# A change to a kernel

A Trainium2 kernel in Tile for eight cores. Each change is traced through the code before it is run; then its result is given, and at the end why.

## The reference

~~~python
import numpy as np
import jax
import jax.numpy as jnp
def _softmax(x, axis=-1):
    return jax.nn.softmax(x, axis=axis)
def _gelu(x):
    return jax.nn.gelu(x, approximate=True)
def _silu(x):
    return jax.nn.silu(x)
def _sigmoid(x):
    return jax.nn.sigmoid(x)
def _layernorm(x, axis=-1, eps=1e-05):
    m = jnp.mean(x, axis=axis, keepdims=True)
    v = jnp.var(x, axis=axis, keepdims=True)
    return (x - m) / jnp.sqrt(v + eps)
def _scatter_add(tgt, idx, src, axis=0):
    return tgt.at[idx].add(src)
def _segment_sum(src, seg, n):
    return jax.ops.segment_sum(src, seg, n)
kernel_name = 'mk_macaron_d1_jaxref_r4_6ec191'
def setup_float32(seed: int=0):
    np.random.seed(seed)
    _w = jnp.asarray
    def _L0_attn_setup():
        import jax, jax.numpy as jnp
        import numpy as np
        import math
        D_MODEL = 256
        NUM_HEADS = 16
        HEAD_DIM = D_MODEL // NUM_HEADS
        key = jax.random.key(0)
        k_x, k_qkv, k_o = jax.random.split(key, 3)
        B, S = (2, 512)
        x = jax.random.normal(k_x, (B, S, D_MODEL), dtype=jnp.float32)
        sigma_qkv = math.sqrt(2.0 / (D_MODEL + 3 * D_MODEL))
        w_qkv = jax.random.truncated_normal(k_qkv, -3.0, 3.0, (3 * D_MODEL, D_MODEL), dtype=jnp.float32) * sigma_qkv
        sigma_o = math.sqrt(2.0 / (D_MODEL + D_MODEL))
        w_out = jax.random.truncated_normal(k_o, -3.0, 3.0, (D_MODEL, D_MODEL), dtype=jnp.float32) * sigma_o
        return {'x': x, 'w_qkv': w_qkv, 'w_out': w_out}
    _L0_attn_in = _L0_attn_setup()
    def _L0_ffn_setup():
        import jax, jax.numpy as jnp
        import numpy as np
        K = 2
        key = jax.random.key(0)
        ks = jax.random.split(key, 9)
        B, S, D, O, E = (4, 256, 256, 256, 8)
        sc = 0.02
        return {'x': jax.random.normal(ks[0], (B, S, D), dtype=jnp.float32), 'gate_w': jax.random.normal(ks[1], (D, E), dtype=jnp.float32) * sc, 'gate_b': jax.random.normal(ks[2], (E,), dtype=jnp.float32) * sc, 'w1': jax.random.normal(ks[3], (E, D, O), dtype=jnp.float32) * sc, 'b1': jax.random.normal(ks[4], (E, O), dtype=jnp.float32) * sc, 'w2': jax.random.normal(ks[5], (E, O, O), dtype=jnp.float32) * sc, 'b2': jax.random.normal(ks[6], (E, O), dtype=jnp.float32) * sc, 'w3': jax.random.normal(ks[7], (E, O, O), dtype=jnp.float32) * sc, 'b3': jax.random.normal(ks[8], (E, O), dtype=jnp.float32) * sc}
    _L0_ffn_in = _L0_ffn_setup()
    _d = {'L0_attn_x': _L0_attn_in['x'], 'L0_attn_w_qkv': _L0_attn_in['w_qkv'], 'L0_attn_w_out': _L0_attn_in['w_out'], 'L0_ffn_gate_w': _L0_ffn_in['gate_w'], 'L0_ffn_gate_b': _L0_ffn_in['gate_b'], 'L0_ffn_w1': _L0_ffn_in['w1'], 'L0_ffn_b1': _L0_ffn_in['b1'], 'L0_ffn_w2': _L0_ffn_in['w2'], 'L0_ffn_b2': _L0_ffn_in['b2'], 'L0_ffn_w3': _L0_ffn_in['w3'], 'L0_ffn_b3': _L0_ffn_in['b3']}
    _x0 = _d['L0_attn_x']
    _d['L0_attn_x'] = jax.random.normal(jax.random.fold_in(jax.random.key(0), 1), (1, 4096, 256), dtype=_x0.dtype)
    del _x0
    return _d
def reference_float32(L0_attn_x, L0_attn_w_qkv, L0_attn_w_out, L0_ffn_gate_w, L0_ffn_gate_b, L0_ffn_w1, L0_ffn_b1, L0_ffn_w2, L0_ffn_b2, L0_ffn_w3, L0_ffn_b3):
    def _L0_attn_ref(x, w_qkv, w_out):
        import jax, jax.numpy as jnp
        import numpy as np
        import math
        D_MODEL = 256
        NUM_HEADS = 16
        HEAD_DIM = D_MODEL // NUM_HEADS
        B, S, _ = x.shape
        qkv = jnp.einsum('bsi,oi->bso', x, w_qkv)
        q, k, v = jnp.split(qkv, 3, axis=-1)
        def to_heads(t):
            return t.reshape(B, S, NUM_HEADS, HEAD_DIM).transpose(0, 2, 1, 3)
        q, k, v = (to_heads(q), to_heads(k), to_heads(v))
        scale = 1.0 / math.sqrt(HEAD_DIM)
        logits = jnp.einsum('bhsd,bhtd->bhst', q, k) * scale
        mask = jnp.tril(jnp.ones((S, S), dtype=bool))
        neg_inf = jnp.finfo(jnp.float32).min
        logits = jnp.where(mask, logits, neg_inf)
        probs = jax.nn.softmax(logits, axis=-1)
        probs = probs * mask.astype(probs.dtype)
        out = jnp.einsum('bhst,bhtd->bhsd', probs, v)
        out = out.transpose(0, 2, 1, 3).reshape(B, S, D_MODEL)
        return jnp.einsum('bsi,oi->bso', out, w_out)
    def _L0_ffn_ref(x, gate_w, gate_b, w1, b1, w2, b2, w3, b3):
        import jax, jax.numpy as jnp
        import numpy as np
        K = 2
        E = gate_w.shape[-1]
        logits = jnp.einsum('bsd,de->bse', x, gate_w) + gate_b
        probs = jax.nn.softmax(logits, axis=1)
        vals, idx = jax.lax.top_k(probs, K)
        h = jax.nn.relu(jnp.einsum('bsd,edo->ebso', x, w1) + b1[:, None, None, :])
        h = jax.nn.relu(jnp.einsum('ebso,eop->ebsp', h, w2) + b2[:, None, None, :])
        y = jax.nn.relu(jnp.einsum('ebso,eop->ebsp', h, w3) + b3[:, None, None, :])
        onehot = jax.nn.one_hot(idx, E, dtype=x.dtype)
        w_tok = jnp.einsum('bske,bsk->bse', onehot, vals)
        ind = onehot.max(axis=2)
        v = jnp.einsum('ebso,bse->eo', y, w_tok)
        out = jnp.einsum('bse,eo->bso', ind, v)
        return out
    x = L0_attn_x
    x = x + 0.5 * _L0_ffn_ref(_layernorm(x, axis=-1), L0_ffn_gate_w, L0_ffn_gate_b, L0_ffn_w1, L0_ffn_b1, L0_ffn_w2, L0_ffn_b2, L0_ffn_w3, L0_ffn_b3)
    x = x + _L0_attn_ref(_layernorm(x, axis=-1), L0_attn_w_qkv, L0_attn_w_out)
    x = x + 0.5 * _L0_ffn_ref(_layernorm(x, axis=-1), L0_ffn_gate_w, L0_ffn_gate_b, L0_ffn_w1, L0_ffn_b1, L0_ffn_w2, L0_ffn_b2, L0_ffn_w3, L0_ffn_b3)
    return x
_drawn_inputs = setup_float32
def setup_float32(seed=0):
    import zlib
    import numpy as np
    out = dict(_drawn_inputs(seed))
    spreads = {}
    factors = {'L0_ffn_gate_w': 8.0,
     'L0_ffn_gate_b': 8.0,
     'L0_ffn_w1': 8.0,
     'L0_ffn_b1': 8.0,
     'L0_ffn_w2': 8.0,
     'L0_ffn_b2': 8.0,
     'L0_ffn_w3': 8.0,
     'L0_ffn_b3': 8.0}
    for name, (base, spread) in spreads.items():
        noise = np.random.default_rng([zlib.crc32(name.encode()), seed]).standard_normal(out[name].shape)
        drawn = base * np.exp(spread * noise) if base else spread * noise
        out[name] = jnp.asarray(drawn.astype(out[name].dtype))
    for name, factor in factors.items():
        out[name] = (out[name] * factor).astype(out[name].dtype)
    return out
def setup_inputs():
    return {k: jnp.asarray(v).astype(jnp.bfloat16) for k, v in setup_float32(0).items()}
def reference(**inputs):
    out = reference_float32(**{k: v.astype(jnp.float32) for k, v in inputs.items()})
    return jax.tree.map(lambda v: v.astype(jnp.bfloat16), out)
~~~

## The kernel

This version passes the check below. Parts that the changes do not touch are left out, as marked.

~~~python
from contextlib import ExitStack
from concourse import mybir
import concourse.bass as bass
BF = mybir.dt.bfloat16
F = mybir.dt.float32
U32 = mybir.dt.uint32
ACT = mybir.ActivationFunctionType
ALU = mybir.AluOpType
AX = mybir.AxisListType
ENG = mybir.EngineType
G = [list(range(8))]
EPS = 1e-5
THR = 3.5
MS = {ENG.PE, ENG.Activation, ENG.DVE}
def input_shard_spec():
    return {}
def kernel(tc, ins, outs):
    nc = tc.nc
    out = outs[0]
    ins = {n: t[tuple([slice(None)] * len(t.shape))] for n, t in ins.items()}
    x = ins["L0_attn_x"]
    wq, wo = ins["L0_attn_w_qkv"], ins["L0_attn_w_out"]
    def exchange(*items):
        with tc.collective(replica_groups=G, shared_outs=[d for d, _, _, _ in items], sems=len(items)) as cc:
            incs = [cc.remote_dma_broadcast_einops(d, s, remote_sem=sem, **{mode: pat}) for (d, s, mode, pat), sem in zip(items, cc.sems)]
            for (d, _, _, _), sem, inc in zip(items, cc.sems, incs):
                cc.wait_inc(sem, inc, acquire=[d])
    with tc.sbuf_pool(name="const", bufs=1) as cp, tc.sbuf_pool(name="work", bufs=2) as wp:
        PS = {}
        def open_psum(**sizes):
            PS["stack"] = ExitStack()
            for n, k in sizes.items():
                PS[n] = PS["stack"].enter_context(tc.psum_pool(name="ps" + n, bufs=k, reuse_waits="tile"))
        def close_psum():
            PS.pop("stack").close()
        open_psum(L=3, O=1, M=1)
        def L(shape, dt=F):
            return PS["L"].tile(shape, dt, name="lg", tag="lg")
        def M(shape, dt=F):
            return PS["M"].tile(shape, dt, name="mm", tag="mm")
        cache = {}
        def C(shape, dt, name):
            if name not in cache:
                cache[name] = cp.tile(shape, dt, name=name)
            return cache[name]
        pid = nc.scalar.partition_id()
        xb = cp.tile([128, 4, 256], BF, name="xb")
        xv = x[0].rearrange("(c r p) d -> p r c d", r=8, p=128)
        nc.scalar.dma_start(out=xb[:], in_=xv[:, bass.ds(pid, 1), :, :].rearrange("p r c d -> p (r c) d"))
        w = cp.tile([128, 8, 3, 2, 256], BF, name="w")
        bnat = cp.tile([128, 3, 256], BF, name="bnat")
        nc.vector.memset(bnat[:].bitcast(U32), 0)
        gwb = cp.tile([128, 2, 8], BF, name="gwb")
        b3bc = cp.tile([128, 8, 256], BF, name="b3bc")
        gbb = cp.tile([8, 1], BF, name="gbb")
        for i in range(3):
            nc.sync.dma_start(out=bnat[:8, i, :], in_=ins["L0_ffn_b%d" % (i + 1)])
        wqn = cp.tile([128, 6, 256], BF, name="wqn")
        won = cp.tile([128, 2, 256], BF, name="won")
# ... lines 60 to 71 left out
        identf = cp.tile([128, 128], F, name="identf")
        nc.gpsimd.memset(identf[:], 0.0)
        nc.gpsimd.affine_select(out=identf[:], in_=identf[:], pattern=[[-1, 128]], compare_op=ALU.not_equal, fill=1.0, base=0, channel_multiplier=1)
        ident = cp.tile([128, 128], BF, name="ident")
        mhalf = cp.tile([128, 4], F, name="mhalf")
        epst = cp.tile([128, 1], F, name="epst")
        ones = cp.tile([128, 128], BF, name="ones")
        zeros = cp.tile([128, 384], BF, name="zeros")
        ones8f = cp.tile([8, 128], F, name="ones8f")
# ... lines 81 to 86 left out
        blk = cp.tile([128, 128], BF, name="blk")
# ... lines 88 to 91 left out
        oneh = cp.tile([128, 8, 128], BF, name="oneh")
        nc.gpsimd.tensor_copy(out=oneh[:], in_=identf[:, :8].unsqueeze(2).to_broadcast([128, 8, 128]))
        cap = cp.tile([128, 128], BF, name="cap")
        nc.gpsimd.memset(cap[:], 3.0e38)
        nc.gpsimd.affine_select(out=cap[:], in_=cap[:], pattern=[[1, 128]], compare_op=ALU.is_ge, fill=0.0, base=0, channel_multiplier=-1)
        gbf = cp.tile([8, 1], F, name="gbf")
        bT = cp.tile([128, 3, 2, 8], F, name="bT")
        x1 = cp.tile([128, 4, 256], F, name="x1")
        x2 = cp.tile([128, 4, 256], F, name="x2")
        x2b = cp.tile([128, 4, 256], BF, name="x2b")
        hTb = cp.tile([128, 2, 512], BF, name="hTb")
        hTl = cp.tile([128, 2, 512], BF, name="hTl")
        y = cp.tile([128, 4, 8, 256], BF, name="y")
        lt = cp.tile([128, 4, 8], F, name="lt")
        lT = cp.tile([8, 512], F, name="lT")
        x2all = cp.tile([128, 4, 8, 256], BF, name="x2all")
        wqT = cp.tile([128, 2, 2, 2, 128], BF, name="wqT")
        wvT = cp.tile([128, 2, 256], BF, name="wvT")
        woT = cp.tile([128, 2, 256], BF, name="woT")
        QK, V = [], []
        for c in range(4):
            QK.append(cp.tile([128, 2, 8, 128], BF, name="QK%d" % c))
            V.append(cp.tile([128, 8, 48], BF, name="V%d" % c))
# ... lines 115 to 117 left out
        Os = [cp.tile([128, 8, 32], BF, name="Os%d" % c) for c in range(4)]
        at = [cp.tile([128, 8, 32], BF, name="at%d" % c) for c in range(4)]
        stat1 = cp.tile([8, 1, 2], F, name="stat1")
        stat2 = cp.tile([8, 4, 2], F, name="stat2")
        safe = cp.tile([1, 1], mybir.dt.int32, name="safe")
        h32 = cp.tile([128, 4, 256], F, name="h32")
        for t in (C([128, 4, 128], BF, "indT1"), C([128, 256], BF, "vh1"), C([128, 256], BF, "vh2"), C([128, 4, 8, 128], BF, "iall")):
            nc.gpsimd.memset(t[:].bitcast(U32), 0)
        def act_copy(o, i):
            nc.scalar.activation(out=o, in_=i, func=ACT.Copy)
        def dve_copy(o, i):
            nc.vector.tensor_copy(out=o, in_=i)
        def warm(k, n="M"):
            p = M([128, 384]) if n == "M" else PS[n].tile([128, 384], F, name="ov")
            for _ in range(k):
                nc.tensor.matmul(p[:], lhsT=zeros[:, :128], rhs=zeros[:], start=True, stop=True)
        def ln_mv(srcs):
            n = len(srcs)
            st = wp.tile([128, 4, 6], F, name="st", bufs=4)
            mv = wp.tile([128, 4, 2], F, name="mv", bufs=4)
            for t in range(n):
                nc.vector.bn_stats(out=st[:, t, :], in_=srcs[t])
            for t in range(n):
                nc.vector.bn_aggr(out=mv[:, t, :], in_=st[:, t, :])
            return mv
        def ln_rs(mv, n, on_pool):
            rs = wp.tile([128, 4], F, name="rs", bufs=4)
            if on_pool:
                nc.gpsimd.tensor_scalar(out=rs[:, :n], in0=mv[:, :n, 1], scalar1=EPS, scalar2=None, op0=ALU.add)
                nc.gpsimd.tensor_tensor(out=rs[:, :n], in0=rs[:, :n], in1=mhalf[:, :n], op=ALU.pow)
            else:
                lv = wp.tile([128, 4], F, name="lv", bufs=4)
                nc.scalar.activation(out=lv[:, :n], in_=mv[:, :n, 1], func=ACT.Ln, bias=epst[:])
                nc.scalar.activation(out=rs[:, :n], in_=lv[:, :n], func=ACT.Exp, scale=-0.5)
            return rs
        def ln_apply(dst, src, mv, rs, t):
            nc.vector.tensor_scalar(out=dst, in0=src, scalar1=mv[:, t, 0:1], scalar2=rs[:, t : t + 1], op0=ALU.subtract, op1=ALU.mult)
        def mlp(t0, nt, split):
# ... lines 156 to 158 left out
            def l12(e, layer):
                fused = split and nt == 1 and layer == 1 and e >= 6
                def mm(p, half=None):
                    src = hTb[:, :, c0 : c0 + n] if layer == 0 else hs[e, 0][:]
                    if half is not None:
# ... lines 164 to 168 left out
                    for m in range(2):
                        if fused:
                            nc.tensor.matmul(p[:, m * n : (m + 1) * n], lhsT=bnat[:, layer, m * 128 : (m + 1) * 128], rhs=oneh[:, e, :n], start=True, stop=False)
                        for k in range(2):
                            nc.tensor.matmul(p[:, m * n : (m + 1) * n], lhsT=w[:, e, layer, k, m * 128 : (m + 1) * 128], rhs=src[:, k, :], start=k == 0 and not fused, stop=k == 1)
                def ev(p):
                    h = wp.tile([128, 2, n], BF, name="h%d" % layer, tag="h%d_%d" % (layer, n), bufs=3)
                    if fused:
                        nc.scalar.activation(out=h[:].rearrange("p m t -> p (m t)"), in_=p[:, : 2 * n], func=ACT.Relu)
                    for m in range(0 if fused else 2):
                        bias = bT[:, layer, m, e : e + 1]
                        src = p[:, m * n : (m + 1) * n]
                        if split and not (layer == 1 and e in dve2):
                            nc.scalar.activation(out=h[:, m, :], in_=src, func=ACT.Relu, bias=bias)
                        else:
                            nc.vector.tensor_scalar(out=h[:, m, :], in0=src, scalar1=bias, scalar2=0.0, op0=ALU.add, op1=ALU.max)
                    hs[e, layer] = h
                return layer, e, mm, ev
            def l3(e, ts):
                def mm(p):
                    h = hs[e, 1]
                    for t in ts:
                        for k in range(2):
                            nc.tensor.matmul(p[:, (t - ts[0]) * 256 : (t - ts[0] + 1) * 256], lhsT=h[:, k, t * 128 : (t + 1) * 128], rhs=w[:, e, 2, k, :], start=k == 0, stop=k == 1)
                def ev(p):
                    for t in ts[::2]:
                        tt = min(2, nt - t)
                        nc.vector.scalar_tensor_tensor(out=y[:, t0 + t : t0 + t + tt, e, :], in0=p[:, (t - ts[0]) * 256 : (t - ts[0] + tt) * 256].rearrange("p (t o) -> p t o", t=tt), scalar=-1.0, in1=b3bc[:, e, :].unsqueeze(1).to_broadcast([128, tt, 256]), op0=ALU.mult, op1=ALU.min)
                return 2 if ts[-1] == nt - 1 else 3, e, mm, ev
            steps = []
            for s in range(10):
                if s < 8:
                    steps.append(l12(s, 0))
                if 1 <= s < 9:
                    steps.append(l12(s - 1, 1))
                if s == 9 and nt == 4:
                    steps += [l3(7, (0, 1)), l3(7, (2, 3))]
                elif s >= 2:
                    steps.append(l3(s - 2, range(nt)))
            return steps
        def run_mlp(steps, ps, cols):
            for layer, e, mm, ev in steps:
                p = ps([128, cols])
                mm(p)
                ev(p)
                yield layer, e
        def tr_mm(p, hsrc):
            for k in range(2):
                nc.tensor.transpose(p[:, k, :], hsrc[:, k * 128 : (k + 1) * 128], identf[:])
        def tr_lo(p, c):
            sl = slice(c * 128, (c + 1) * 128)
            nc.vector.tensor_tensor(out=hTl[:, :, sl], in0=p, in1=hTb[:, :, sl], op=ALU.subtract)
        def tr_hl(ps, hsrc, c, act):
            p = ps([128, 2, 128])[:]
            tr_mm(p, hsrc)
            (act_copy if act else dve_copy)(hTb[:, :, c * 128 : (c + 1) * 128], p)
            tr_lo(p, c)
        def gate1(ps, c0, n):
            p = ps([128, 512])
            i = 0
            for hh in (hTb, hTl):
                for k in range(2):
                    nc.tensor.matmul(p[:8, :n], lhsT=gwb[:, k, :], rhs=hh[:, k, c0 : c0 + n], start=i == 0, stop=i == 3)
                    i += 1
            nc.vector.tensor_scalar(out=lT[:, c0 : c0 + n], in0=p[:8, :n], scalar1=gbf[:], scalar2=None, op0=ALU.add)
        def gate2(ps, t0, nt):
            p = ps([128, 4, 8])
            for t in range(nt):
                nc.tensor.transpose(p[:, t, :], lT[:, (t0 + t) * 128 : (t0 + t + 1) * 128], identf[:8, :8])
            dve_copy(lt[:, t0 : t0 + nt, :], p[:, :nt, :])
        def stats(stat, c0, n):
            nm = wp.tile([8, 1], F, name="nm")
            ex = wp.tile([8, 512], F, name="ex", bufs=1)
            nc.vector.reduce_max(out=stat[:, 0:1], in_=lT[:, c0 : c0 + n], axis=AX.X)
            nc.vector.tensor_scalar(out=nm[:], in0=stat[:, 0:1], scalar1=-1.0, scalar2=None, op0=ALU.mult)
            nc.scalar.activation(out=ex[:, :n], in_=lT[:, c0 : c0 + n], func=ACT.Exp, bias=nm[:], accum_out=stat[:, 1:2])
        def send_stats(stat, ns, which):
            allst = C([8, 8, 2 * ns], F, "allst%d" % which)
            exchange((allst[:], stat[:].rearrange("p c f -> p (c f)"), "repeat", "R p f -> S p R f"))
            return allst
        def route(ps, which, allst, ns, box):
            av = allst[:].rearrange("p r (c f) -> p (r c) f", f=2)
            mz = wp.tile([8, 2], F, name="mz")
            nmg = wp.tile([8, 1], F, name="nmg")
            ew = wp.tile([8, 8 * ns], F, name="ew")
            nc.vector.reduce_max(out=mz[:, 0:1], in_=av[:, :, 0], axis=AX.X)
            nc.vector.tensor_scalar(out=nmg[:], in0=mz[:, 0:1], scalar1=-1.0, scalar2=None, op0=ALU.mult)
            nc.scalar.activation(out=ew[:], in_=av[:, :, 0], func=ACT.Exp, bias=nmg[:])
            dgm = wp.tile([8, 8], F, name="dgm")
            nc.vector.tensor_scalar(out=dgm[:], in0=identf[:8, :8], scalar1=mz[:, 0:1], scalar2=None, op0=ALU.mult)
            yield
            es = wp.tile([8, 8 * ns], F, name="es")
            zs = wp.tile([8, 1], F, name="zs")
            nc.vector.scalar_tensor_tensor(out=es[:], in0=ew[:], scalar=1.0, in1=av[:, :, 1], op0=ALU.mult, op1=ALU.mult, accum_out=zs[:])
            nc.scalar.activation(out=mz[:, 1:2], in_=zs[:], func=ACT.Ln)
            yield
            dg = wp.tile([8, 8], F, name="dg")
            nc.vector.scalar_tensor_tensor(out=dg[:], in0=identf[:8, :8], scalar=mz[:, 1:2], in1=dgm[:], op0=ALU.mult, op1=ALU.add)
            yield
            if which == 2:
                yield
            p = ps([128, 8])
            nc.tensor.matmul(p[:], lhsT=ones8f[:], rhs=dg[:], start=True, stop=True)
            a = wp.tile([128, 4, 8], F, name="a")
            nc.vector.tensor_tensor(out=a[:], in0=lt[:], in1=p[:].unsqueeze(1).to_broadcast([128, 4, 8]), op=ALU.subtract)
            pr = wp.tile([128, 4, 8], F, name="pr")
            nc.scalar.activation(out=pr[:], in_=a[:], func=ACT.Exp)
            t8 = wp.tile([128, 4, 8], F, name="t8")
            for t in range(4):
                nc.vector.max(out=t8[:, t, :], in_=a[:, t, :])
            ind = wp.tile([128, 4, 8], F, name="ind")
            nc.vector.tensor_tensor(out=ind[:], in0=a[:], in1=t8[:, :, 1:2].to_broadcast([128, 4, 8]), op=ALU.is_ge)
            indr = wp.tile([128, 4, 2, 8], BF, name="indr", bufs=1)
            nc.vector.tensor_scalar(out=indr[:], in0=ind[:].unsqueeze(2).to_broadcast([128, 4, 2, 8]), scalar1=0.5, scalar2=None, op0=ALU.mult)
            yield
            wt = wp.tile([128, 4, 8], F, name="wt")
            nc.vector.scalar_tensor_tensor(out=wt[:], in0=pr[:], scalar=-1.0, in1=ind[:], op0=ALU.mult, op1=ALU.mult)
            whl = wp.tile([128, 4, 8, 2], BF, name="whl", bufs=1)
            nc.vector.tensor_copy(out=whl[:, :, :, 0], in_=wt[:])
            nc.vector.tensor_tensor(out=whl[:, :, :, 1], in0=wt[:], in1=whl[:, :, :, 0], op=ALU.subtract)
            yield
            yield
            box["whl"] = whl
            p = ps([128, 8, 2])
            for t in range(4):
                nc.tensor.matmul(p[:].rearrange("p a b -> p (a b)"), lhsT=ones[:], rhs=whl[:, t].rearrange("p a b -> p (a b)"), start=t == 0, stop=t == 3)
            wsb = wp.tile([128, 8], F, name="wsb")
            nc.vector.tensor_reduce(out=wsb[:], in_=p[:], axis=AX.X, op=ALU.add)
            corr = wp.tile([128, 2, 8], F, name="corr")
            nc.vector.tensor_tensor(out=corr[:], in0=bT[:, 2], in1=wsb[:].unsqueeze(1).to_broadcast([128, 2, 8]), op=ALU.mult)
            box["corr"] = corr
            yield
            indT = C([128, 4, 128], BF, "indT%d" % which)
            p = ps([128, 4, 128], BF)
            for t in range(4):
                nc.tensor.transpose(p[:16, t, :], indr[:, t, :, :].rearrange("p a b -> p (a b)"), ident[:])
            act_copy(indT[:16], p[:16])
            box["indT"] = indT
            if which == 2:
                iall = C([128, 4, 8, 128], BF, "iall")
                exchange((iall[:16], indT[:16], "repeat", "R p c i -> S p c R i"))
            yield
        def vzero():
            p = PS["O"].tile([128, 2, 8, 12], F, name="ov")
            nc.tensor.matmul(p[:].rearrange("p a b c -> p (a b c)"), lhsT=zeros[:, :128], rhs=zeros[:, :192], start=True, stop=False, skip_group_check=True)
            return p
        def vacc(p, whl, e):
            for t in range(4):
                for m in range(2):
                    nc.tensor.matmul(p[:, m, e, 0:2], lhsT=y[:, t, e, m * 128 : (m + 1) * 128], rhs=whl[:, t, e, :], start=False, stop=t == 3, skip_group_check=True)
        def vgather(p, corr, which):
            vr = wp.tile([128, 2, 8], F, name="vr")
            nc.vector.tensor_reduce(out=vr[:], in_=p[:, :, :, 0:2], axis=AX.X, op=ALU.add)
            vs = C([128, 2, 8], F, "vs%d" % which)
            nc.vector.tensor_tensor(out=vs[:], in0=vr[:], in1=corr[:], op=ALU.subtract)
            vall = C([128, 2, 8, 8], F, "vall%d" % which)
            exchange((vall[:], vs[:], "repeat", "R p m e -> S p m R e"))
            return vall
        def vsplit(ps, vall, which):
            vsum = wp.tile([128, 2, 8], F, name="vsum")
            hl = wp.tile([128, 2, 2, 8], BF, name="hl")
            nc.vector.tensor_reduce(out=vsum[:], in_=vall[:].rearrange("p m r e -> p m e r"), axis=AX.X, op=ALU.add)
            nc.vector.tensor_copy(out=hl[:, :, 0, :], in_=vsum[:])
            nc.vector.tensor_tensor(out=hl[:, :, 1, :], in0=vsum[:], in1=hl[:, :, 0, :], op=ALU.subtract)
            vh = C([128, 256], BF, "vh%d" % which)
            for m in range(2):
                p = ps[m]([128, 128], BF)
                nc.tensor.transpose(p[:16], hl[:, m].rearrange("p h e -> p (h e)"), ident[:])
                (act_copy, dve_copy)[m](vh[:16, m * 128 : (m + 1) * 128], p[:16])
            return vh
        def ffn_rest(g, which, allst, ns, box, psr, vp, gap, stride, last=()):
            r = route(psr, which, allst, ns, box)
            ready, done, n = [], 0, 0
            for layer, e in g:
                n += 1
                if layer == 2:
                    ready.append(e)
                if n > gap and (n - gap) % stride == 0 and (which == 1 or "corr" not in box):
                    next(r, 0)
                if "whl" in box and done < len(ready) - 1:
                    vacc(vp, box["whl"], done)
                    done += 1
            while "corr" not in box:
                next(r)
            if which == 1:
                next(r, 0)
            for f in last:
                f()
            while done < 8:
                vacc(vp, box["whl"], done)
                done += 1
            return r
        def wq_tr(k, ps):
            p = ps([128, 6, 128], BF)
            for m in range(6):
                nc.tensor.transpose(p[:, m, :], wqn[:, m, k * 128 : (k + 1) * 128], ident[:])
            sv = p[:, 0:4, :].rearrange("p (j m) (s h d) -> p j m s h d", j=2, h=2, d=16)
            for hh in range(2):
                for j in range(2):
                    act_copy(wqT[:, k, hh, j, :].rearrange("p (m s d) -> p m s d", m=2, d=16), sv[:, j, :, :, hh])
            act_copy(wvT[:, k, :].rearrange("p (m i) -> p m i", m=2), p[:, 4:6, :])
        def wo_tr(ps):
            p = ps([128, 2, 2, 128], BF)
            for k in range(2):
                for m in range(2):
                    nc.tensor.transpose(p[:, k, m, :], won[:, m, k * 128 : (k + 1) * 128], ident[:])
            act_copy(woT[:].rearrange("p k (m i) -> p k m i", m=2), p[:])
        def wo_later():
            wo_tr(M)
            yield
        gr = C([128, 2, 4, 128], BF, "gr")
        fr = C([128, 4], F, "fr")
        def bound():
            p = M([128, 4, 128])
            for i in range(4):
                for k in range(2):
                    nc.tensor.matmul(p[:, i, :], lhsT=wqT[:, k, i // 2, i % 2, :], rhs=wqT[:, k, i // 2, i % 2, :], start=k == 0, stop=k == 1)
            nc.vector.tensor_tensor(out=gr[:, 0], in0=p[:], in1=blk[:].unsqueeze(1).to_broadcast([128, 4, 128]), op=ALU.mult)
            yield
            p = M([128, 4, 128])
            for i in range(4):
                nc.tensor.matmul(p[:, i, :], lhsT=gr[:, 0, i, :], rhs=gr[:, 0, i, :], start=True, stop=True)
            dve_copy(gr[:, 1], p[:])
            yield
            p = M([128, 4, 128])
            for i in range(4):
                nc.tensor.matmul(p[:, i, :], lhsT=gr[:, 1, i, :], rhs=gr[:, 1, i, :], start=True, stop=True)
            g4 = wp.tile([128, 4, 128], F, name="g4", bufs=1)
            gc = wp.tile([128, 4, 128], F, name="gc", bufs=1)
            dve_copy(gc[:], p[:])
            yield
            nc.gpsimd.tensor_tensor(out=g4[:], in0=gc[:], in1=gc[:], op=ALU.mult)
            yield "free"
            nc.vector.reduce_sum(out=fr[:], in_=g4[:], axis=AX.X)
            frb = C([128, 4], BF, "frb")
            dve_copy(frb[:], fr[:])
            yield "free"
            p = M([128, 4])
            nc.tensor.matmul(p[:], lhsT=blk[:], rhs=frb[:], start=True, stop=True)
            fs = wp.tile([128, 2, 2], F, name="fs", bufs=1)
            dve_copy(fs[:].rearrange("p a b -> p (a b)"), p[:])
            ok = wp.tile([128, 2], F, name="ok", bufs=1)
            nc.vector.tensor_tensor(out=ok[:], in0=fs[:, :, 0], in1=fs[:, :, 1], op=ALU.mult)
            okb = wp.tile([128, 2], BF, name="okb", bufs=1)
            nc.vector.tensor_scalar(out=okb[:], in0=ok[:], scalar1=THR, scalar2=None, op0=ALU.is_le)
            oks = C([128, 1], BF, "oks")
            nc.vector.tensor_tensor(out=oks[:], in0=okb[:, 0:1], in1=okb[:, 1:2], op=ALU.mult)
            yield
            p = M([1, 1])
            nc.tensor.matmul(p[:], lhsT=oks[:], rhs=ones[:, 0:1], start=True, stop=True)
            dve_copy(safe[:], p[:])
            yield
        def qkv(px, c, ps, pre):
# ... lines 422 to 424 left out
            hb = wp.tile([128, 256], BF, name="hb", bufs=4)
            ln_apply(hb[:], px[c], mv, rs, 0)
            yield
            p = (ps if pre else M)([128, 2, 128], BF)
            for k in range(2):
                nc.tensor.transpose(p[:, k, :], hb[:, k * 128 : (k + 1) * 128], ident[:])
            hT = wp.tile([128, 2, 128], BF, name="hT")
            (act_copy if pre else dve_copy)(hT[:], p[:])
            yield
            if pre:
# ... lines 435 to 447 left out
            p = PS["O"].tile([128, 256], F, name="ov") if pre else M([128, 256])
# ... lines 449 to 454 left out
        def qk(u, Ps):
            j, T = u
            off = max(0, T - 4 * j)
            lg = L([128, 2, 512])
            wd = 512 - off * 128
            for hh in range(2):
                b = 64 * hh
                nc.tensor.matmul(lg[:, hh, :wd], lhsT=QK[T // 8][b : b + 64, 1, T % 8, :], rhs=QK[j // 2][b : b + 64, 0, 4 * (j % 2) + off : 4 * (j % 2) + 4, :], start=True, stop=True)
            P = wp.tile([128, 2, 512], BF, name="P", bufs=7)
            nc.scalar.activation(out=P[:, :, :wd], in_=lg[:, :, :wd], func=ACT.Exp, scale=0.25)
            Ps[u] = P
        def mask(u, Ps):
            j, T = u
            if T >= 4 * j:
                P = Ps[u]
                nc.vector.tensor_tensor(out=P[:, :, :128], in0=P[:, :, :128], in1=cap[:].unsqueeze(1).to_broadcast([128, 2, 128]), op=ALU.min)
        def pv(u, Ps, ovs, last, first):
            j, T = u
            off = max(0, T - 4 * j)
            if first:
                ovs[j] = PS["O"].tile([128, 4, 2, 48], F, name="ov")
                nc.tensor.matmul(ovs[j][:].rearrange("p a b c -> p (a b c)"), lhsT=zeros[:, :128], rhs=zeros[:], start=True, stop=False, skip_group_check=True)
            P = Ps.pop(u)
# ... lines 478 to 480 left out
            if last:
                r = wp.tile([128, 4, 2], F, name="r")
# ... lines 483 to 527 left out
        def send_out(c):
            exchange((at[c][:], Os[c][:], "rearrange", "R p S f -> S p R f"))
        def piece(c, ps, fast):
            p = ps([128, 2, 128], BF)
            av = at[c][:].rearrange("p r f -> p (r f)")
            for k in range(2):
                nc.tensor.transpose(p[:, k, :], av[:, k * 128 : (k + 1) * 128], ident[:])
            atT = wp.tile([128, 2, 128], BF, name="atT")
            dve_copy(atT[:], p[:])
            yield
            p = ps([128, 256])
            for k in range(2):
                nc.tensor.matmul(p[:], lhsT=atT[:, k, :], rhs=woT[:, k, :], start=k == 0, stop=k == 1)
            nc.vector.tensor_tensor(out=x2[:, c, :], in0=p[:], in1=x1[:, c, :], op=ALU.add)
            mv = ln_mv([x2[:, c, :]])
            rs = ln_rs(mv, 1, not fast)
            nc.gpsimd.tensor_copy(out=x2b[:, c, :], in_=x2[:, c, :])
            exchange((x2all[:, c], x2b[:, c, :], "repeat", "R p f -> S p R f"))
            yield
            if not fast:
                yield "free"
                yield "free"
            h3 = wp.tile([128, 256], F, name="h3")
            ln_apply(h3[:], x2[:, c, :], mv, rs, 0)
            yield "free"
            tr_hl(ps, h3, c, fast)
            yield "solo"
            gate1(ps, c * 128, 128)
            yield
            stats(stat2[:, c], c * 128, 128)
            gate2(ps, c, 1)
            yield
        light, heavy, later = [], [], {}
        def background(slot, full, wide, early):
            if slot and (background.was_heavy or early or not full):
                return
            before, background.was_heavy = background.was_heavy, False
            while light:
# ... lines 566 to 571 left out
                light.pop(0)
            while heavy and not heavy[0]:
                heavy.pop(0)
            if heavy:
                background.was_heavy = True
                p = M([128, 512])
                two = [heavy[0].pop(0) for _ in range(min(2 if wide and not slot else 1, len(heavy[0])))]
                for i, (_, _, mm, _) in enumerate(two):
                    mm(p[:, 256 * i : 256 * i + 256])
                for i, (_, _, _, ev) in enumerate(two):
                    ev(p[:, 256 * i : 256 * i + 256])
            elif full and not before and not slot:
                warm(2)
        background.was_heavy = False
        def pause(k):
            for _ in range(k):
                yield "free"
        def spaced(steps, k):
            for tag in steps:
                yield tag or "solo"
                yield from pause(k)
        def then_experts(c):
            heavy.append(mlp(c, 1, False))
            if c in later:
                light.append(later.pop(c))
            yield "free"
        def finished(j):
            c = j // 2
            if j % 2 == 1:
                send_out(c)
                if c < 3:
                    light.extend([pause(3), piece(c, M, False), then_experts(c)])
        def rest():
            attend(range(8), background, finished)
            while light or any(heavy):
                background(0, True, True, False)
            close_psum()
            open_psum(L=6, O=1, M=1)
            warm(2)
            g = run_mlp(mlp(3, 1, True), L, 256)
            for i, _ in enumerate(piece(3, L, True)):
                if i < 3:
                    warm((2, 9, 1)[i])
                elif i == 3 or i == 4:
                    next(g)
            allst = send_stats(stat2, 4, 2)
            vp = vzero()
            box2 = {}
            r2 = ffn_rest(g, 2, allst, 4, box2, L, vp, 6, 2)
            iall = C([128, 4, 8, 128], BF, "iall")
            vall = vgather(vp, box2["corr"], 2)
            for _ in r2:
                pass
            close_psum()
            open_psum(F=7, V=1)
            def T():
                return PS["F"].tile([128, 2, 256], F, name="fin", tag="fin")
            def added(i):
                p = T()
                nc.tensor.matmul(p[:].rearrange("p j d -> p (j d)"), lhsT=ident[:], rhs=x2all[:, i // 4, 2 * (i % 4) : 2 * (i % 4) + 2, :].rearrange("p j d -> p (j d)"), start=True, stop=False, skip_group_check=True)
                return p
            pre = {i: added(i) for i in (0, 2, 4, 6)}
            dummy = PS["V"].tile([128, 384], F, name="mv", tag="mv")
            for _ in range(1):
                nc.tensor.matmul(dummy[:], lhsT=zeros[:, :128], rhs=zeros[:], start=True, stop=True)
            vh = vsplit((lambda sh, dt: PS["V"].tile(sh, dt, name="mv", tag="mv"), lambda sh, dt: PS["F"].tile(sh, dt, name="fin", tag="fin")), vall, 2)
            ovw = out[0].rearrange("(c r p) d -> p c r d", r=8, p=128)
            for i in range(16):
                c, r = i // 4, 2 * (i % 4)
                p = T() if i % 2 else pre.pop(i)
                for j in range(2):
                    nc.tensor.matmul(p[:, j, :], lhsT=iall[:, c, r + j, :], rhs=vh[:], start=i % 2 == 1, stop=True, skip_group_check=True)
                paired = i >= 4
                if not (paired and i % 2):
                    ot = wp.tile([128, 4, 256], BF, name="ot", bufs=8)
                half = 2 * (paired and i % 2)
                if i % 2:
                    nc.vector.tensor_tensor(out=ot[:, half : half + 2, :], in0=p[:], in1=x2all[:, c, r : r + 2, :], op=ALU.add)
                else:
                    act_copy(ot[:, 0:2, :], p[:])
                if not paired:
                    nc.sync.dma_start(out=ovw[:, c, r : r + 2, :], in_=ot[:, 0:2, :])
                elif i % 2:
                    nc.sync.dma_start(out=ovw[:, c, r - 2 : r + 2, :], in_=ot[:])
                if i % 2 and i + 7 < 16:
                    pre[i + 7] = added(i + 7)
            close_psum()
        def row_max():
            neg = wp.tile([128, 2, 32], BF, name="neg", bufs=1)
            for T in range(32):
                mx = wp.tile([128, 2, 8], F, name="mx")
                for gidx in range(T // 4 + 1):
# ... lines 664 to 669 left out
                    if gidx == T // 4:
                        sc = wp.tile([128, 2, 512], F, name="sc", bufs=1)
                        act_copy(sc[:, :, :wd], src)
                        nc.gpsimd.affine_select(out=sc[:, :, wd - 128 : wd], in_=sc[:, :, wd - 128 : wd], pattern=[[0, 2], [-1, 128]], compare_op=ALU.is_ge, fill=-3.0e38, base=0, channel_multiplier=1)
                        src = sc[:, :, :wd]
                    nc.vector.reduce_max(out=mx[:, :, gidx], in_=src, axis=AX.X)
                m1 = wp.tile([128, 2], F, name="m1")
                nc.vector.reduce_max(out=m1[:], in_=mx[:, :, : T // 4 + 1], axis=AX.X)
                nc.vector.tensor_scalar(out=neg[:, :, T], in0=m1[:], scalar1=-1.0, scalar2=None, op0=ALU.mult)
            for hh in range(2):
                p = M([128, 128], BF)
                nc.tensor.transpose(p[:32, :], neg[:, hh, :], ident[:])
                nt = wp.tile([32, 128], BF, name="nt")
                dve_copy(nt[:], p[:32, :])
                for c in range(4):
                    nc.sync.dma_start(out=QK[c][64 * hh + 16 : 64 * hh + 17, 0, :, :], in_=nt[8 * c : 8 * c + 8, :])
        nc.scalar.preload_act_table_set("natural_log_exp_and_others")
        box1 = {}
        with tc.manual_schedule(engines=MS):
            warm(15, "O")
# ... lines 690 to 692 left out
            for t in range(5):
# ... lines 694 to 696 left out
                if t > 0:
                    ln_apply(h32[:, t - 1, :], xb[:, t - 1, :], mvs[t - 1][0], mvs[t - 1][1], 0)
                    pt.append((L if t < 3 else M)([128, 2, 128])[:] if t < 4 else PS["O"].tile([128, 2, 128], F, name="ov")[:])
                    tr_mm(pt[t - 1], h32[:, t - 1, :])
                    act_copy(hTb[:, :, (t - 1) * 128 : t * 128], pt[t - 1])
                if t == 3:
                    p0 = L([128, 1024])
# ... lines 704 to 706 left out
                tr_lo(pt[t], t)
            p = L([128, 3, 2, 8], BF)
            for i in range(3):
                for m in range(2):
                    nc.tensor.transpose(p[:, i, m, :], bnat[:8, i, m * 128 : (m + 1) * 128], ident[:8, :8])
            act_copy(bT[:], p[:])
            ev0(p0)
            dve_copy(gbf[:], gbb[:])
            g = run_mlp(steps, L, 1024)
            gate1(M, 0, 512)
            next(g)
            gate2(M, 0, 4)
            stats(stat1[:, 0], 0, 512)
            allst = send_stats(stat1, 1, 1)
            vp = vzero()
            ffn_rest(g, 1, allst, 1, box1, M, vp, 3, 2, last=(lambda: wq_tr(0, L), lambda: wq_tr(1, L)))
            vall = vgather(vp, box1["corr"], 1)
            pa, pb, pc = L([128, 2, 512]), L([128, 2, 512]), L([128, 2, 512])
            px = [pa[:, 0, 0:256], pb[:, 0, 0:256], pb[:, 1, 0:256], pc[:, 0, 0:256]]
            for c in range(4):
                nc.tensor.matmul(px[c], lhsT=ident[:], rhs=xb[:, c, :], start=True, stop=False, skip_group_check=True)
            def warm_pc(k):
                for _ in range(k):
                    nc.tensor.matmul(pc[:, 1, :384], lhsT=zeros[:, :128], rhs=zeros[:], start=True, stop=True)
            warm(3)
            box1["vh"] = vsplit((M, lambda sh, dt: PS["O"].tile(sh, dt, name="ov")), vall, 1)
            warm_pc(2)
            for c in range(4):
                nc.tensor.matmul(px[c], lhsT=box1["indT"][:, c, :], rhs=box1["vh"][:], start=False, stop=True, skip_group_check=True)
            warm(6)
            srcs = [px[0]] + [x1[:, c, :] for c in range(1, 4)]
            q = [qkv(srcs, c, L, c < 1) for c in range(4)]
            next(q[0])
            act_copy(x1[:, 1:3, :], pb[:, :, 0:256])
            act_copy(x1[:, 3, :], px[3])
            next(q[0])
            next(q[0])
# ... lines 744 to 746 left out
            next(q[0])
            act_copy(x1[:, 0, :], px[0])
            next(q[1])
            next(q[2])
            next(q[1])
            def others():
                for i in (1, 1, 2, 3, 2, 2, 3, 2, 3, 3, 3):
                    next(q[i])
                    yield
# ... lines 756 to 758 left out
        safe_r = nc.values_load(safe[0:1, 0:1], min_val=0, max_val=128)
        with tc.If(safe_r < 128):
            open_psum(L=3, O=1, M=1)
            row_max()
            rest()
~~~

## The check

Each version is built for the chip and then run in the instruction-level simulator with its race detector on. The run must end, and the outputs must be finite and agree with the reference within bounds. A version can fail by a data race, a semaphore race, a deadlock, NaN or inf, wrong values, a read of memory that it has not written, or a refusal by the build. The simulator fills memory that was never written with NaN and refuses most reads of bytes that still belong to an earlier tile. Tile gives a tile its slot at its first write; tiles of one tag take their slots in the order in which the code first writes them, while other ready work may be reordered; a deadlock over slots is found when the kernel is built.

## Change 1, to the kernel above

~~~diff
--- before.py
+++ after.py
@@ -260,13 +260,13 @@
             es = wp.tile([8, 8 * ns], F, name="es")
             zs = wp.tile([8, 1], F, name="zs")
             nc.vector.scalar_tensor_tensor(out=es[:], in0=ew[:], scalar=1.0, in1=av[:, :, 1], op0=ALU.mult, op1=ALU.mult, accum_out=zs[:])
+            if which == 2:
+                yield
             nc.scalar.activation(out=mz[:, 1:2], in_=zs[:], func=ACT.Ln)
             yield
             dg = wp.tile([8, 8], F, name="dg")
             nc.vector.scalar_tensor_tensor(out=dg[:], in0=identf[:8, :8], scalar=mz[:, 1:2], in1=dgm[:], op0=ALU.mult, op1=ALU.add)
             yield
-            if which == 2:
-                yield
             p = ps([128, 8])
             nc.tensor.matmul(p[:], lhsT=ones8f[:], rhs=dg[:], start=True, stop=True)
             a = wp.tile([128, 4, 8], F, name="a")
@@ -276,19 +276,31 @@
             t8 = wp.tile([128, 4, 8], F, name="t8")
             for t in range(4):
                 nc.vector.max(out=t8[:, t, :], in_=a[:, t, :])
-            ind = wp.tile([128, 4, 8], F, name="ind")
+            ind = wp.tile([128, 4, 8], BF, name="ind", bufs=1)
             nc.vector.tensor_tensor(out=ind[:], in0=a[:], in1=t8[:, :, 1:2].to_broadcast([128, 4, 8]), op=ALU.is_ge)
-            indr = wp.tile([128, 4, 2, 8], BF, name="indr", bufs=1)
-            nc.vector.tensor_scalar(out=indr[:], in0=ind[:].unsqueeze(2).to_broadcast([128, 4, 2, 8]), scalar1=0.5, scalar2=None, op0=ALU.mult)
-            yield
+            yield
+            def indicator():
+                indT = C([128, 4, 128], BF, "indT%d" % which)
+                p = ps([128, 4, 128], BF)
+                for t in range(4):
+                    nc.tensor.transpose(p[:8, t, :], ind[:, t, :], ident[:])
+                nc.scalar.activation(out=indT[:8], in_=p[:8], func=ACT.Copy, scale=0.5)
+                box["indT"] = indT
+                if which == 2:
+                    iall = C([128, 4, 8, 128], BF, "iall")
+                    exchange((iall[:8], indT[:8], "repeat", "R p c i -> S p c R i"))
             wt = wp.tile([128, 4, 8], F, name="wt")
             nc.vector.scalar_tensor_tensor(out=wt[:], in0=pr[:], scalar=-1.0, in1=ind[:], op0=ALU.mult, op1=ALU.mult)
             whl = wp.tile([128, 4, 8, 2], BF, name="whl", bufs=1)
             nc.vector.tensor_copy(out=whl[:, :, :, 0], in_=wt[:])
             nc.vector.tensor_tensor(out=whl[:, :, :, 1], in0=wt[:], in1=whl[:, :, :, 0], op=ALU.subtract)
             yield
-            yield
+            if which == 1:
+                yield
             box["whl"] = whl
+            if which == 2:
+                indicator()
+                yield
             p = ps([128, 8, 2])
             for t in range(4):
                 nc.tensor.matmul(p[:].rearrange("p a b -> p (a b)"), lhsT=ones[:], rhs=whl[:, t].rearrange("p a b -> p (a b)"), start=t == 0, stop=t == 3)
@@ -298,16 +310,9 @@
             nc.vector.tensor_tensor(out=corr[:], in0=bT[:, 2], in1=wsb[:].unsqueeze(1).to_broadcast([128, 2, 8]), op=ALU.mult)
             box["corr"] = corr
             yield
-            indT = C([128, 4, 128], BF, "indT%d" % which)
-            p = ps([128, 4, 128], BF)
-            for t in range(4):
-                nc.tensor.transpose(p[:16, t, :], indr[:, t, :, :].rearrange("p a b -> p (a b)"), ident[:])
-            act_copy(indT[:16], p[:16])
-            box["indT"] = indT
-            if which == 2:
-                iall = C([128, 4, 8, 128], BF, "iall")
-                exchange((iall[:16], indT[:16], "repeat", "R p c i -> S p c R i"))
-            yield
+            if which == 1:
+                indicator()
+                yield
         def vzero():
             p = PS["O"].tile([128, 2, 8, 12], F, name="ov")
             nc.tensor.matmul(p[:].rearrange("p a b c -> p (a b c)"), lhsT=zeros[:, :128], rhs=zeros[:, :192], start=True, stop=False, skip_group_check=True)
@@ -325,25 +330,23 @@
             exchange((vall[:], vs[:], "repeat", "R p m e -> S p m R e"))
             return vall
         def vsplit(ps, vall, which):
-            vsum = wp.tile([128, 2, 8], F, name="vsum")
-            hl = wp.tile([128, 2, 2, 8], BF, name="hl")
-            nc.vector.tensor_reduce(out=vsum[:], in_=vall[:].rearrange("p m r e -> p m e r"), axis=AX.X, op=ALU.add)
-            nc.vector.tensor_copy(out=hl[:, :, 0, :], in_=vsum[:])
-            nc.vector.tensor_tensor(out=hl[:, :, 1, :], in0=vsum[:], in1=hl[:, :, 0, :], op=ALU.subtract)
+            vsum = wp.tile([128, 2, 8], BF, name="vsum")
+            with nc.allow_low_precision("sums are taken in fp32 and rounded once"):
+                nc.vector.tensor_reduce(out=vsum[:], in_=vall[:].rearrange("p m r e -> p m e r"), axis=AX.X, op=ALU.add)
             vh = C([128, 256], BF, "vh%d" % which)
             for m in range(2):
                 p = ps[m]([128, 128], BF)
-                nc.tensor.transpose(p[:16], hl[:, m].rearrange("p h e -> p (h e)"), ident[:])
-                (act_copy, dve_copy)[m](vh[:16, m * 128 : (m + 1) * 128], p[:16])
+                nc.tensor.transpose(p[:8], vsum[:, m], ident[:])
+                (act_copy, dve_copy)[m](vh[:8, m * 128 : (m + 1) * 128], p[:8])
             return vh
-        def ffn_rest(g, which, allst, ns, box, psr, vp, gap, stride, last=()):
+        def ffn_rest(g, which, allst, ns, box, psr, vp, at, last=()):
             r = route(psr, which, allst, ns, box)
             ready, done, n = [], 0, 0
             for layer, e in g:
                 n += 1
                 if layer == 2:
                     ready.append(e)
-                if n > gap and (n - gap) % stride == 0 and (which == 1 or "corr" not in box):
+                if n in at and "indT" not in box or n in at and which == 2 and "corr" not in box:
                     next(r, 0)
                 if "whl" in box and done < len(ready) - 1:
                     vacc(vp, box["whl"], done)
@@ -617,11 +620,9 @@
             allst = send_stats(stat2, 4, 2)
             vp = vzero()
             box2 = {}
-            r2 = ffn_rest(g, 2, allst, 4, box2, L, vp, 6, 2)
+            ffn_rest(g, 2, allst, 4, box2, L, vp, (6, 8, 9, 11, 13, 15, 17, 19))
             iall = C([128, 4, 8, 128], BF, "iall")
             vall = vgather(vp, box2["corr"], 2)
-            for _ in r2:
-                pass
             close_psum()
             open_psum(F=7, V=1)
             def T():
@@ -719,7 +720,7 @@
             stats(stat1[:, 0], 0, 512)
             allst = send_stats(stat1, 1, 1)
             vp = vzero()
-            ffn_rest(g, 1, allst, 1, box1, M, vp, 3, 2, last=(lambda: wq_tr(0, L), lambda: wq_tr(1, L)))
+            ffn_rest(g, 1, allst, 1, box1, M, vp, range(5, 40, 2), last=(lambda: wq_tr(0, L), lambda: wq_tr(1, L)))
             vall = vgather(vp, box1["corr"], 1)
             pa, pb, pc = L([128, 2, 512]), L([128, 2, 512]), L([128, 2, 512])
             px = [pa[:, 0, 0:256], pb[:, 0, 0:256], pb[:, 1, 0:256], pc[:, 0, 0:256]]
~~~

### Trace

1. Hunks in order.
 - `route`, first part: the extra `which == 2` yield moves from after `dg` to between `zs` and `Ln`. No buffer changes.
 - `route`, second part: `ind` becomes BF with `bufs=1`, and `indr` goes. `indicator()` transposes `ind` [128,8] into `p[:8, t, :]`, writes `indT[:8]` with `scale=0.5`, and for `which == 2` exchanges `iall[:8]`. One yield becomes conditional.
 - `route`, third part: the old 16-row transpose, copy and exchange go. `indicator()` runs last for `which == 1` and before `corr` for `which == 2`.
 - `vsplit`: `hl` goes and `vsum` is BF under `allow_low_precision`. Rows `p[:8]` and `vh[:8]` replace 16.
 - `ffn_rest`: the parameter `at` replaces `gap, stride`, with a new stepping condition.
 - `rest`: the tuple of eight positions replaces `6, 2`, and the drain of `r2` goes.
 - First layer: `range(5, 40, 2)` replaces `3, 2`.

2. Does `route` for `which == 2` still finish? Its pieces, one per `next`:
 - 1: `mz`, `ew`, `dgm`; 2: `es`, `zs`; 3: `Ln`; 4: `dg`.
 - 5: matmul through `ind`; 6: `wt`, `whl`; 7: `box["whl"]`, `indicator()`; 8: `corr`.
 
 `mlp(3, 1, True)` gives 8 + 8 + 8 = 24 steps. `next(g)` at i == 3 and 4 takes two, if `piece` yields that far; it has at least six yields. So n runs to 22. The positions 6, 8, 9, 11, 13, 15, 17, 19 give exactly eight calls. At n = 17 `indT` enters the box; at n = 19 the second clause (`which == 2 and "corr" not in box`) still calls piece 8. The exchange of `iall` is traced before `corr` exists, so removing `for _ in r2` loses nothing.

3. Does `vacc` keep up? At n = 17 the loop is on step 19. Layer 2 steps are at 6, 9, 12, 15, 18, 21, 23, 24, so `ready` holds five and `done` starts at 0. One `vacc` follows per trip, for an expert whose `y` is already written. The closing `while done < 8` takes the rest. `while "corr" not in box` does nothing, so `vgather` has its `corr`.

4. `which == 1`: pieces are 1 `mz`…; 2 `es`, `Ln`; 3 `dg`; 4 through `ind`; 5 `whl`; 6 empty; 7 `whl` published and `corr`; 8 `indicator()`. `nt == 4` gives 8 + 8 + 7 + 2 = 25 steps, one taken by `next(g)`, so n reaches 24. Calls fall at 5, 7, …, 19, and piece 8 sets `indT` at 19. At 21 the first clause is false and the second needs `which == 2`. The later `next(r, 0)` only ends the generator, with default 0. `box1["indT"]` exists before its matmul.

5. Does the name `at` hide the attention tiles? It does inside `ffn_rest` only. That body uses `at` only in `n in at`; `send_out` and `piece` close over the outer list. Closed.

6. Are rows 8 to 127 of the matmul operands written? The final matmul reads `iall[:, c, r + j, :]` and `vh[:]` over 128 partitions; the first layer reads `box1["indT"][:, c, :]`. The loop over `indT1`, `vh1`, `vh2`, `iall` memsets all of each to 0 under those cached names. New writes reach rows 0 to 7, so rows 8 to 15 stay 0 and contribute 0. `indT2` is not memset, but only `indT[:8]` is written and sent. No unwritten byte is read.

7. Legality of the new operands.
 - `ind` is BF holding 1.0 and 0.0, exact. `ident` is BF and `p` is BF, so the transpose writes its input dtype. Eight columns become eight partitions from 0, and each innermost run is 128 BF elements, even and word-aligned, as the Trainium skill's PSUM page requires for 2-byte transposes.
 - `wt` mixes F `pr` and BF `ind`, both in SBUF from partition 0.
 - ACT reads PSUM BF and writes SBUF BF. The skill's ScalarE page gives `func(scale * in + bias)`, so Copy with 0.5 yields exactly 0.5 or 0.
 - `tensor_reduce` writes BF into SBUF inside the permission for low precision.
 - `vsum[:, m]` is [128,8] BF against `ps[m]([128,128], BF)`, and `[:8]` shapes match on both copies.

8. PSUM slots. `ps` in `indicator` is M for layer 1 (one slot) and L for layer 2 (six one-bank slots). In layer 1 the previous M tile is the `corr` sum, whose reader `wsb` is issued in piece 7, before the new tile's first write. The new tile's reader is the `indT` copy, traced at once after the transposes, so the following `warm(3)` or `vsplit` can take the slot. In layer 2, `ind` is produced at piece 5, two pieces before the PE transposes. The `p` of `indicator` is released by ACT with nothing later needed. No slot cycle appears. `vp` is in O, so a transpose clearing `has_written` bits in an L or M bank cannot touch its accumulation.

9. `ind` with `bufs=1`: the first route's transposes and `wt` precede the second route's write, and Tile orders the slot's reuse. `indr` also had one slot. SBUF shrinks, so no sum is needed.

10. Can the exchanges cross? Previously the `vall` exchange preceded `iall`; now `iall` precedes `vall` on every core. The `iall` payload depends only on local `ind`, after `allst`. So no core must receive `vall` before sending `iall`. Each exchange names its own output, source and semaphore, with `acquire=[d]`. The DMA covers 8 partitions, as `allst` does from `stat`. The local memset of `iall` is an ordinary write before `shared_outs=[d]` declares it to peers. `indT2` is rewritten only if `rest()` runs again inside the `If`, where the earlier send is a tracked reader.

11. Values. The old hi and lo rows gave `v` nearly fp32; now it is rounded once to BF, about 2^-9 relative at most. With weights of spread 0.16 the expert outputs are a few units, so each `v` near 2 errs by up to about 0.004, halved by 0.5. For the output that is about its own BF rounding. For layer 2 routing, `x1` moves by a relative 0.0007 or so, moving logits of spread 2.5 by about 0.002; a handful of 4096 tokens may swap their second expert. `Os`, `at` and `hb` are BF already and carry errors of this size into `x2`. `0.5` appears once, in `indT`, and the negative sign of `wt` is unchanged, so scale stays right.

12. Weighing. `attend`, `background`, `bound`, `l12`, `mlp`, `qkv` and `row_max` are partly left out; no changed line rests on them. The riskiest new access is the 128-row read of `iall` and `vh` with only eight rows filled, closed by the memset loop. The riskiest value change is BF `v`, of the order of existing rounding. The forecast is a pass, with the bounds of the comparison as the remaining doubt.

Verdict before the run: it passes the check (chance of passing: 87 in 100).

### Result

The version passed the check.

## Why change 1 passed

A near version gave wrong values:

~~~text
AssertionError: relative error 1.013711e+00 > 2e-2
assert 1.0137112776218897 < 0.02
~~~

From that version to this one:

~~~diff
--- before.py
+++ after.py
@@ -285,5 +285,5 @@
                 for t in range(4):
                     nc.tensor.transpose(p[:8, t, :], ind[:, t, :], ident[:])
-                act_copy(indT[:8], p[:8])
+                nc.scalar.activation(out=indT[:8], in_=p[:8], func=ACT.Copy, scale=0.5)
                 box["indT"] = indT
                 if which == 2:
~~~

The easiest thing to lose was the factor in `x + 0.5 * _L0_ffn_ref(...)`. The kernel before the change held it in `indr`, written with `scalar1=0.5`, so a plain `act_copy(indT[:16], p[:16])` carried it on. The change deletes `indr` and transposes `ind`, whose `is_ge` leaves only 1.0 and 0.0. The factor now lives solely in `nc.scalar.activation(out=indT[:8], in_=p[:8], func=ACT.Copy, scale=0.5)`. It cannot sit in `ind`, because `wt` multiplies by `ind` and must use the full weight.

The near version differs by that one line: `act_copy(indT[:8], p[:8])`. Every selected expert then adds `v`, not half of it, in both FFN layers, since both call `route`. Nothing is unwritten or unordered, so the run ends with finite numbers and `relative error 1.013711e+00 > 2e-2`. An error near 1 fits FFN terms that dominate the output and are doubled; that share is likely, not measured.

The deciding rule comes from the reference and the code. The Trainium skill's ScalarE page adds that an ACTIVATE computes `func(scale * in + bias)`, so Copy gives exactly 0.5 or 0.

Halving the rows to 8 also holds: the early memsets zero `iall`, `indT1`, `vh1` and `vh2`, so rows 8 to 127 of the 128-row matmuls add nothing.

On a chip. No chip run of this version is shown, and a pass in the simulator leaves that open.

The trace in hindsight. The forecast was right. Step 7 found the scale legal and exact, and step 11 that the factor appears once, in `indT`, with the sign of `wt` unchanged; together they decide it. Some statements were false, though none changes the outcome. Step 11's "about 2^-9 relative at most" is too small by a factor of two: BF keeps eight significant bits, so one rounding errs by up to about 2^-8, and a `v` just above 2 by up to about 0.008. Step 12 lists `bound` as partly left out, but it is printed whole. Recounted: the second layer's 24 steps, eight positions and eight pieces agree, as do five ready experts at n = 17.

Step 4's "n reaches 24" rested on left-out lines, since `ev0(p0)` handles a step outside the printed loop; the call at 19 is reached either way. Step 10's second run of `rest()` also leans on them, and step 11's sizes for `v` and for moved logits were estimates. The pass settles that rounding `v` once to BF stays inside the check's bounds.

To carry over. When a change deletes a buffer that also carried a constant factor, find the line that now applies the factor, and check that it is applied exactly once on the path to the output and not on other uses of the source.
